# Sort stage pipeline: a sixteen-unit unrolled head, a shorter DVE schedule lag and drain, and reordered ACT record copies for the first units

A Trainium2 kernel in raw Bass, reviewed for correctness before it was run.

## The reference

~~~python
import numpy as np
import jax
import jax.numpy as jnp
def _softmax(x, axis=-1):
    return jax.nn.softmax(x, axis=axis)
def _gelu(x):
    return jax.nn.gelu(x, approximate=True)
def _silu(x):
    return jax.nn.silu(x)
def _sigmoid(x):
    return jax.nn.sigmoid(x)
def _layernorm(x, axis=-1, eps=1e-05):
    m = jnp.mean(x, axis=axis, keepdims=True)
    v = jnp.var(x, axis=axis, keepdims=True)
    return (x - m) / jnp.sqrt(v + eps)
def _scatter_add(tgt, idx, src, axis=0):
    return tgt.at[idx].add(src)
def _segment_sum(src, seg, n):
    return jax.ops.segment_sum(src, seg, n)
kernel_name = 'mk_gnn_resnorm_d1_gnn_r8_e929a3'
def setup_inputs(seed: int=0):
    np.random.seed(seed)
    _w = jnp.asarray
    def _rec_inputs():
        import jax
        import jax.numpy as jnp
        _gk = jax.random.key(seed)
        x = -0.000202 + 1 * jax.random.normal(jax.random.fold_in(_gk, 1), (12500, 64), jnp.float32)
        _s = jax.random.randint(jax.random.fold_in(_gk, 2), (200000,), 0, 12500, jnp.int32)
        _d = jax.random.randint(jax.random.fold_in(_gk, 3), (200000,), 0, 12500, jnp.int32)
        _loop = jnp.arange(12500, dtype=jnp.int32)
        src = jnp.concatenate([_s, _d, _loop])
        dst = jnp.concatenate([_d, _s, _loop])
        _o = jnp.argsort(dst, stable=True)
        src = src[_o]
        dst = dst[_o]
        edge_attr_18 = 0.000175535 + 1.00015 * jax.random.normal(jax.random.fold_in(_gk, 11), (412500, 18), jnp.float32)
        return (x, src, dst, edge_attr_18)
    x, src, dst, edge_attr_18 = _rec_inputs()
    def _L0_gnn_setup():
        import jax, jax.numpy as jnp
        import numpy as np
        N = 12500
        E = 200000
        DIM = 64
        H = 4
        D = 8
        DH = D * H
        VD = DIM // H
        RPE_IN = 18
        key = jax.random.key(seed)
        ks = jax.random.split(key, 12)
        x = jax.random.normal(ks[0], (N, DIM), dtype=jnp.float32)
        edge_index = jax.random.randint(ks[1], (2, E), 0, N, dtype=jnp.int64)
        edge_attr = jax.random.normal(ks[2], (E, RPE_IN), dtype=jnp.float32)
        sc = lambda fan_in: 1.0 / np.sqrt(fan_in)
        qkv_w = jax.random.uniform(ks[3], (DIM, 2 * DH + DIM), jnp.float32, -sc(DIM), sc(DIM))
        qkv_b = jax.random.uniform(ks[4], (2 * DH + DIM,), jnp.float32, -sc(DIM), sc(DIM))
        k_rpe_w = jax.random.uniform(ks[5], (RPE_IN, DH), jnp.float32, -sc(RPE_IN), sc(RPE_IN))
        k_rpe_b = jax.random.uniform(ks[6], (DH,), jnp.float32, -sc(RPE_IN), sc(RPE_IN))
        q_rpe_w = jax.random.uniform(ks[7], (RPE_IN, DH), jnp.float32, -sc(RPE_IN), sc(RPE_IN))
        q_rpe_b = jax.random.uniform(ks[8], (DH,), jnp.float32, -sc(RPE_IN), sc(RPE_IN))
        v_rpe_w = jax.random.uniform(ks[9], (RPE_IN, DIM), jnp.float32, -sc(RPE_IN), sc(RPE_IN))
        v_rpe_b = jax.random.uniform(ks[10], (DIM,), jnp.float32, -sc(RPE_IN), sc(RPE_IN))
        return {'x': x, 'edge_index': edge_index, 'edge_attr': edge_attr, 'qkv_w': qkv_w, 'qkv_b': qkv_b, 'k_rpe_w': k_rpe_w, 'k_rpe_b': k_rpe_b, 'q_rpe_w': q_rpe_w, 'q_rpe_b': q_rpe_b, 'v_rpe_w': v_rpe_w, 'v_rpe_b': v_rpe_b}
    _L0_gnn_all = _L0_gnn_setup()
    _L0_gnn_in = {k: v for k, v in _L0_gnn_all.items() if k in ('qkv_w', 'qkv_b', 'k_rpe_w', 'k_rpe_b', 'q_rpe_w', 'q_rpe_b', 'v_rpe_w', 'v_rpe_b')}
    del _L0_gnn_all
    return {'x': x, 'src': src, 'dst': dst, 'edge_attr_18': edge_attr_18, 'L0_gnn_qkv_w': _L0_gnn_in['qkv_w'], 'L0_gnn_qkv_b': _L0_gnn_in['qkv_b'], 'L0_gnn_k_rpe_w': _L0_gnn_in['k_rpe_w'], 'L0_gnn_k_rpe_b': _L0_gnn_in['k_rpe_b'], 'L0_gnn_q_rpe_w': _L0_gnn_in['q_rpe_w'], 'L0_gnn_q_rpe_b': _L0_gnn_in['q_rpe_b'], 'L0_gnn_v_rpe_w': _L0_gnn_in['v_rpe_w'], 'L0_gnn_v_rpe_b': _L0_gnn_in['v_rpe_b']}
def reference(x, src, dst, edge_attr_18, L0_gnn_qkv_w, L0_gnn_qkv_b, L0_gnn_k_rpe_w, L0_gnn_k_rpe_b, L0_gnn_q_rpe_w, L0_gnn_q_rpe_b, L0_gnn_v_rpe_w, L0_gnn_v_rpe_b):
    import jax
    import jax.numpy as jnp
    def _L0_gnn_ref(x, edge_index, edge_attr, qkv_w, qkv_b, k_rpe_w, k_rpe_b, q_rpe_w, q_rpe_b, v_rpe_w, v_rpe_b):
        import jax, jax.numpy as jnp
        import numpy as np
        N = 12500
        E = 200000
        DIM = 64
        H = 4
        D = 8
        DH = D * H
        VD = DIM // H
        RPE_IN = 18
        n = x.shape[0]
        e = edge_index.shape[1]
        qkv = x @ qkv_w + qkv_b
        q = qkv[:, :DH].reshape(n, H, D)
        k = qkv[:, DH:2 * DH].reshape(n, H, D)
        v = qkv[:, 2 * DH:].reshape(n, H, VD)
        s = edge_index[0]
        t = edge_index[1]
        scale = jnp.float32(D) ** (-0.5)
        qe = q[s] * scale
        qe = qe + (edge_attr @ q_rpe_w + q_rpe_b).reshape(e, H, D)
        ke = k[t] + (edge_attr @ k_rpe_w + k_rpe_b).reshape(e, H, D)
        ve = v[t] + (edge_attr @ v_rpe_w + v_rpe_b).reshape(e, H, VD)
        compat = jnp.einsum('ehd,ehd->eh', qe, ke)
        m = jax.ops.segment_max(compat, s, num_segments=n)
        ex = jnp.exp(compat - m[s])
        den = jax.ops.segment_sum(ex, s, num_segments=n)
        attn = ex / (den[s] + 1e-16)
        msg = (ve * attn[..., None]).reshape(e, DIM)
        out = jax.ops.segment_sum(msg, s, num_segments=n)
        return out
    edge_index = jnp.stack([src, dst])
    x = _layernorm(x + _L0_gnn_ref(x, edge_index, edge_attr_18, L0_gnn_qkv_w, L0_gnn_qkv_b, L0_gnn_k_rpe_w, L0_gnn_k_rpe_b, L0_gnn_q_rpe_w, L0_gnn_q_rpe_b, L0_gnn_v_rpe_w, L0_gnn_v_rpe_b), axis=-1)
    return x
_drawn_inputs = setup_inputs
def setup_inputs(seed=0):
    import zlib
    import numpy as np
    out = dict(_drawn_inputs(seed))
    spreads = {}
    factors = {}
    for name, (base, spread) in spreads.items():
        noise = np.random.default_rng([zlib.crc32(name.encode()), seed]).standard_normal(out[name].shape)
        drawn = base * np.exp(spread * noise) if base else spread * noise
        out[name] = jnp.asarray(drawn.astype(out[name].dtype))
    for name, factor in factors.items():
        out[name] = (out[name] * factor).astype(out[name].dtype)
    return out
~~~

## The kernel before

This version passed the check below.

Parts that the change does not touch are left out, as marked.

~~~python
import math
from contextlib import ExitStack
import numpy as np
import concourse.bass as bass
from concourse import mybir
F32 = mybir.dt.float32
BF16 = mybir.dt.bfloat16
I16 = mybir.dt.int16
I32 = mybir.dt.int32
ALU = mybir.AluOpType
ACT = mybir.ActivationFunctionType
AX = mybir.AxisListType
P = 128
N, E = 12500, 412500
DIM, H, D = 64, 4, 8
DH, VD = H * D, DIM // H
ATTR = 18
NB = math.ceil(N / P)
NN = NB * P
CT = 4
CE = CT * P
NU = 8
NS = 4
NCH = math.ceil(E / (CE * NU)) * NU
EP = NCH * CE
NT = NCH * CT
KV = DH + DIM
REC = KV + H
K0, V0 = H, H + DH
WP = 101
WG = NCH // WP
WIN = 96
K_ROWS = WIN + ATTR + 1
FEAT = KV + DH
BIG = 1.0e30
S0 = 56
SP = 16
SUM = 4
RB = 4
GN = 14
SX = 16
RROWS = EP + S0 + SX
XG = 7
# ... lines 44 to 46 left out
def gnn_kernel(nc, x, xT, src_lin, src_tiles, dst_lin, dst_tiles, attr, qkv_w, qkv_b, k_rpe_w, k_rpe_b,
               q_rpe_w, q_rpe_b, v_rpe_w, v_rpe_b, out):
    id_dram = nc.dram_tensor("id_dram", (NCH, 3, CE), I16, kind="Internal").ap()
    win_dram = nc.dram_tensor("win_dram", (NCH,), I32, kind="Internal").ap()
    over_dram = nc.dram_tensor("over_dram", (NCH,), F32, kind="Internal").ap()
    kv_dram = nc.dram_tensor("kv_dram", (NN, KV), F32, kind="Internal").ap()
    rec_dram = nc.dram_tensor("rec_dram", (RROWS, REC), F32, kind="Internal").ap()
    with ExitStack() as keep:
        def kept(name, shape, dt=F32):
            return keep.enter_context(nc.sbuf_tensor(name, shape, dt))
        T = dict(
# ... lines 58 to 72 left out
        T["lo_f"] = digits.enter_context(nc.sbuf_tensor("lo_f", [P, NT], F32))
        T["hi_f"] = digits.enter_context(nc.sbuf_tensor("hi_f", [P, NT], F32))
        T["src_f"] = digits.enter_context(nc.sbuf_tensor("src_f", [P, NT], F32))
# ... lines 76 to 81 left out
def tables_stage(nc, T, xT, src_lin, src_tiles, dst_lin, qkv_w, qkv_b, k_rpe_w, k_rpe_b,
# ... lines 83 to 88 left out
    GT, PAIRS, NG = 16, 8, 2
    SIGNS = 6
    HPAIRS = (GT - SIGNS) // 2
    GROUPS = NT // GT
    NXG = NB // XG
    with ExitStack() as ctx:
        def sb(name, shape, dt=F32):
            return ctx.enter_context(nc.sbuf_tensor(name, shape, dt))
        def sem(name):
            return ctx.enter_context(nc.semaphore(name))
# ... lines 99 to 111 left out
        over = sb("over", [WP, WG])
        over_row = sb("over_row", [1, NCH])
        flag_f = sb("flag_f", [1, 1])
        ones = sb("ones", [P, NB])
# ... lines 116 to 129 left out
        ps_hist = ctx.enter_context(nc.psum_tensor("ps_hist", [P, 512], F32))
        ps_sign = ctx.enter_context(nc.psum_tensor("ps_sign", [P, 512], F32))
        ps_half = ctx.enter_context(nc.psum_tensor("ps_half", [P, 512], F32))
        ps_row = ctx.enter_context(nc.psum_tensor("ps_row", [P, 512], F32))
        ps_x = [ctx.enter_context(nc.psum_tensor(f"ps_x{i}", [P, 8, P], F32)) for i in range(2)]
        src_in, srcl_in, dst_in = sem("src_in"), sem("srcl_in"), sem("dst_in")
        w_zero, w_in, wq_in, x_ones = sem("w_zero"), sem("w_in"), sem("wq_in"), sem("x_ones")
        iotas, consts, diag = sem("iotas"), sem("consts"), sem("diag")
        steps = sem("steps")
        lo_made, lo_out = sem("lo_made"), sem("lo_out")
        loc_made, loc_out = sem("loc_made"), sem("loc_out")
# ... lines 141 to 154 left out
        def _(sp):
# ... lines 156 to 186 left out
            def table_out(g, i):
                sp.wait_ge(kv_made, g + 1)
                sp.dma_start(kv_dram[bass.ds(g * XG * P, XG * P), :].rearrange("(b p) f -> p b f", p=P),
                             kvt[i][:, :, :]).then_inc(kv_out[i], 16)
            with sp.Fori(0, NXG // 2 - 1) as it:
                for i in range(2):
                    sp.wait_ge(x_done, 2 * it + i + 1)
                    sp.dma_start(xt[i][0:DIM, :], xT[:, bass.ds((2 * it + 2 + i) * XG * P, XG * P)]).then_inc(x_in[i], 16)
                    table_out(2 * it + i, i)
            for i in range(2):
                table_out(NXG - 2 + i, i)
# ... lines 198 to 218 left out
        def _(dve):
            n = 0
            def step(ins):
                nonlocal n
                n += 1
                ins.then_inc(steps, 1)
                dve.wait_ge(steps, n)
            dve.memset(xt[0][DIM:DIM + 1, :], 1.0).then_inc(x_ones, 1)
            dve.memset(xt[1][DIM:DIM + 1, :], 1.0).then_inc(x_ones, 1)
# ... lines 228 to 245 left out
            def one_hots(g, i):
                def tiles(t, pairs, n):
                    return t[:, bass.ds(GT * g, 2 * pairs)].rearrange("p (k a t) -> p k a t", a=1, t=2).broadcast_to((P, pairs, n, 2))
                dve.wait_ge(tallied, g + 1)
                dve.tensor_tensor(h_lo[i][:, :, :, :], value[:, :, :].unsqueeze(1).broadcast_to((P, PAIRS, P, 2)), tiles(lo_w, PAIRS, P),
# ... lines 251 to 253 left out
            FIRST = 12
            with dve.Fori(0, FIRST // NG) as it:
                for i in range(NG):
                    one_hots(NG * it + i, i)
            dve.wait_ge(dst_in, 32)
            step(dve.tensor_reduce(win_f[:, :], dst_l[:, :, :], AX.X, ALU.min))
# ... lines 260 to 263 left out
            for g in range(WG):
                dve.tensor_scalar(dst_loc[:, g, :], dst_l[:, g, :], win_f[:, g:g + 1], None,
                                  ALU.subtract).then_inc(loc_made, 1)
            dve.wait_ge(srcl_in, 32)
# ... lines 268 to 270 left out
            dve.tensor_copy(src_lin16[:, :, :], srcl_i[:, :, :]).then_inc(lo_made, 1)
            with dve.Fori(FIRST // NG, GROUPS // NG - 1) as it:
                for i in range(NG):
                    one_hots(NG * it + i, i)
            dve.wait_ge(win_in, 32)
            step(dve.reduce_max(flag_f[:, :], over_row[:, :], AX.X))
# ... lines 277 to 290 left out
            step(dve.tensor_sub(incl[:, NB - 1:NB], incl[:, NB - 1:NB], deg[:, NB - 1:NB]))
            step(dve.tensor_scalar(base[:, :], incl[:, :], row_base[:, 0:1], None, ALU.add))
            dve.wait_ge(loc_made, WG)
            dve.wait_ge(flag_made, 1)
# ... lines 295 to 297 left out
        def _(pe):
            pe.sem_inc(tallied, NG)
            pe.wait_ge(consts, 5)
            for ps in (ps_hist, ps_sign):
                nc.tensor.matmul(ps[:, 0:NB + 1], zeros[:, :], zeros[:, 0:NB + 1], start=True, stop=False,
                                 skip_group_check=True)
            def tally(g, i):
                pe.wait_ge(one_rows, g + 1)
                for k in range(GT - SIGNS):
                    nc.tensor.matmul(ps_hist[:, 0:NB], h_lo[i][:, k // 2, :, k % 2], h_hi[i][:, k // 2, :, k % 2],
                                     start=False, stop=False, skip_group_check=True)
                pe.wait_ge(hi_signs, g + 1)
                for k in range(GT - SIGNS, GT):
                    last = nc.tensor.matmul(ps_sign[:, 0:NB + 1], h_lo[i][:, k // 2, :, k % 2], s_hi[i][:, k - (GT - SIGNS), :],
                                            start=False, stop=False, skip_group_check=True)
                last.then_inc(tallied, 1)
            pe.wait_ge(wq_in, 32)
            with pe.Fori(0, NXG // 2) as it:
                for i in range(2):
                    for b in range(XG):
                        tally(2 * XG * it + XG * i + b, (XG * i + b) % NG)
                        if b == 0:
                            pe.wait_ge(x_in[i], 16 * it + 16)
                            pe.wait_ge(q_read, 2 * it + i + 1)
                        last = nc.tensor.matmul(ps_x[i][:, b, :], xt[i][:, b * P:(b + 1) * P], w_qkv[:, :],
                                                start=True, stop=True)
                    last.then_inc(x_done, 1)
            with pe.Fori(NB // NG, GROUPS // NG) as it:
                for i in range(NG):
                    tally(NG * it + i, i)
            pe.wait_ge(sums_made, 1)
            pe.wait_ge(diag, 4)
            nc.tensor.matmul(ps_row[:, 0:1], later[:, :], incl[:, NB - 1:NB], start=True,
                             stop=True).then_inc(rows_summed, 1)
        @block.scalar
        def _(act):
# ... lines 334 to 355 left out
            def groups_of(xg, i, turn, before):
                for b in range(XG):
                    higher(XG * xg + b, (XG * i + b) % NG)
                    if b == 1 and before:
                        tables(xg - 1, (i - 1) % 2, turn + (i - 1) // 2)
            groups_of(0, 0, 0, False)
            with act.Fori(0, NXG // 2 - 1) as it:
                groups_of(2 * it + 1, 1, it, True)
                groups_of(2 * it + 2, 0, it + 1, True)
            groups_of(NXG - 1, 1, NXG // 2 - 1, True)
            with act.Fori(NB // NG, NB // NG + 1) as it:
                for i in range(NG):
                    higher(NG * it + i, i)
            tables(NXG - 1, 1, NXG // 2 - 1)
            with act.Fori(NB // NG + 1, GROUPS // NG) as it:
                for i in range(NG):
                    higher(NG * it + i, i)
def sort_stage(nc, T, x, attr, dst_tiles, id_dram, kv_dram, rec_dram):
    iota_p, ident, later = (T[k] for k in ("iota_p", "ident", "later"))
    lo_f, hi_f, src_f, base, w_attr, win_row, flag = (T[k] for k in ("lo_f", "hi_f", "src_f", "base", "w_attr", "win_row", "flag"))
    deg, y, more = (T[k] for k in ("deg", "y", "more"))
    with ExitStack() as ctx:
        def sb(name, shape, dt=F32):
            return ctx.enter_context(nc.sbuf_tensor(name, shape, dt))
        def sem(name):
            return ctx.enter_context(nc.semaphore(name))
# ... lines 382 to 393 left out
        more_dram = nc.dram_tensor("more_dram", (NB,), I32, kind="Internal").ap()
# ... lines 395 to 397 left out
        ident_b = sb("ident_b", [P, P], BF16)
        ones_b = sb("ones_b", [P, P], BF16)
        number_b = sb("number_b", [P, P], BF16)
        later_b = sb("later_b", [P, P], BF16)
        one = sb("one", [P, 1])
        rank = [sb(f"rank{c}", [P, CT]) for c in range(NU)]
        first = [sb(f"first{c}", [P, CT]) for c in range(NU)]
        place_i = [sb(f"place_i{c}", [P, CT], I32) for c in range(NU)]
        recs = [sb(f"recs{c}", [P, CT, REC + DH]) for c in range(NU)]
        qk = [sb(f"qk{i}", [P, CT, DH]) for i in range(NS)]
        def pb(name, shape):
            return ctx.enter_context(nc.psum_tensor(name, shape, F32))
        ps_const = ctx.enter_context(nc.psum_tensor("ps_const", [P, 8, P], BF16))
        ps_cnt = pb("ps_cnt", [P, 512])
        ps_feat = [pb(f"ps_feat{i}", [P, CT, FEAT]) for i in range(2)]
        ps_look = [pb(f"ps_look{c}", [P, CT, P]) for c in range(NS)]
        slots_set, dst_in = [sem(f"slot_set{c}") for c in range(NU)], sem("sort_dst_in")
        biases = sem("biases")
        const_in, consts_up = sem("const_in"), sem("consts_up")
        deg_up, more_steps, more_made, more_out, last_in = (sem(n) for n in ("deg_up", "more_steps", "more_made", "more_out", "last_in"))
        loaded = [sem(f"loaded{c}") for c in range(NU)]
        lo_hotT_made, dst_hotT_made, hots_made, ranked = sem("lo_hotT_made"), sem("dst_hotT_made"), sem("hots_made"), sem("ranked")
        lo_off, dst_off = sem("lo_off"), sem("dst_off")
        kv_got = [sem(f"kv_got{c}") for c in range(NU)]
        gathers = sem("kv_gathers")
        feats, kv_copied, dotted, filled, totalled = sem("feats"), sem("kv_copied"), sem("dotted"), sem("filled"), sem("totalled")
        counted, table_ready, looked, placed = sem("counted"), sem("table_ready"), sem("looked"), sem("placed")
        scattered = [sem(f"scattered{c}") for c in range(NU)]
        units_sent = sem("units_sent")
        LOADS = {False: 16 * 3, True: 16 * 2}
        def steps(eng, step):
            for u in range(NU):
                step(u, u, 0)
            with eng.Fori(1, NCH // NU - 1) as it:
                for j in range(NU):
                    step(NU * it + j, j, it)
            for u in range(NCH - NU, NCH):
                step(u, u % NU, u // NU)
        def starts(u, n):
            return isinstance(u, int) and u < n
        def ends(u, n):
            return isinstance(u, int) and u >= NCH - n
        def slot(j, turn, back):
            return (j - back) % NU, turn + (j - back) // NU
        def load_loop(sp, general):
            if general:
                sp.dma_start(dst_i[:, :], dst_tiles).then_inc(dst_in, 16)
            def step(u, j, turn):
                if starts(u, NU):
                    sp.wait_ge(slots_set[j], 2)
                else:
                    sp.wait_ge(ranked, u - NU + 1)
                    sp.wait_ge(feats, u - NU + 1)
                at_u = bass.ds(u, 1)
                sp.dma_start(edge_in[j][WIN:WIN + ATTR, :].rearrange("a (j e) -> a j e", j=CT),
                             attr[at_u, :, :].rearrange("u (j a) e -> a (u j) e", j=CT)).then_inc(loaded[j], 16)
                sp.dma_start(ids_b[j][:, :, :], id_dram[at_u, :, :].partition_broadcast(P).rearrange("p a k e -> p (a k) e")).then_inc(loaded[j], 16)
                if not general:
                    w = sp.value_load(win_row[0:1, at_u], min_val=0, max_val=NN - WIN)
                    sp.dma_start(w_in[j][0:WIN, 0:KV], kv_dram[bass.ds(w, WIN), :]).then_inc(loaded[j], 16)
            steps(sp, step)
        def send_loop(pool, general):
            def gather(u, j, turn):
                pool.wait_ge(dst_hotT_made, u + 1)
                pool.sem_inc(gathers, 1)
                for m in range(CT):
                    pool.indirect_dma_start(kvg[j % NS][:, m, :], None, kv_dram,
                                            bass.IndirectOffsetOnAxis(dst_x[j][:, m:m + 1], 0)).then_inc(kv_got[j], 16)
            def send(u, j):
                pool.wait_ge(filled, u + 1)
                pool.wait_ge(totalled, u + 1)
                pool.sem_inc(units_sent, 1)
                for m in range(CT):
                    pool.indirect_dma_start(rec_dram[:, :], bass.IndirectOffsetOnAxis(place_i[j][:, m:m + 1], 0),
                                            recs[j][:, m, 0:REC], None).then_inc(scattered[j], 16)
            def step(u, j, turn):
                if general:
# ... lines 475 to 477 left out
                if not starts(u, LAG):
                    send(u - LAG, slot(j, turn, LAG)[0])
            LAG = 4
            steps(pool, step)
            for u in range(NCH - LAG, NCH):
                send(u, u % NU)
            for j in range(NU):
                pool.wait_ge(scattered[j], 16 * CT * (NCH // NU))
        def vector_loop(dve, general):
            def at_dst(u, j):
                if general:
                    dve.tensor_copy(dst_x[j][:, :], dst_i[:, bass.ds(u * CT, CT)]).then_inc(dst_hotT_made, 1)
            def hots(u, j):
                tiles = bass.ds(u * CT, CT)
                dve.tensor_tensor(lo_hot[j][:, :, :], lo_f[:, tiles].unsqueeze(2).broadcast_to((P, CT, P)),
                                  ps_const[:, 0:1, :].broadcast_to((P, CT, P)), ALU.is_equal)
                dve.tensor_tensor(hi_hot[j][:, :, :], hi_f[:, tiles].unsqueeze(2).broadcast_to((P, CT, NB)),
                                  ps_const[:, 0:1, 0:NB].broadcast_to((P, CT, NB)), ALU.is_equal).then_inc(hots_made, 1)
            def ranks(u, j, turn):
                if not starts(u, NS):
                    dve.wait_ge(ranked, u - NS + 1)
                dve.wait_ge(loaded[j], LOADS[general] * turn + LOADS[general])
                for m in range(CT):
                    before, junk = P * (m + 1), P * (m * (m + 1) // 2)
                    last = dve.scalar_tensor_tensor(
                        matches[j % NS][:, junk:junk + before], ids_b[j][:, 1, 0:before], src_f[:, bass.ds(u * CT + m, 1)],
                        ps_const[:, CT - m:CT + 1, :].rearrange("p a e -> p (a e)"),
                        ALU.is_equal, ALU.mult, accum_out=rank[j][:, m:m + 1])
                last.then_inc(ranked, 1)
            def pick(u, j, m):
                if m == 0:
                    dve.wait_ge(looked, u + 1)
                ins = dve.tensor_tensor_reduce(
                    out=picked[j % NS][:, m, :], in0=hi_hot[j][:, m, :], in1=ps_look[j % NS][:, m, 0:NB], scale=1.0, scalar=0.0,
                    op0=ALU.mult, op1=ALU.add, accum_out=first[j][:, m:m + 1])
                if m == CT - 1:
                    ins.then_inc(placed, 1)
            def place(u, j):
                dve.wait_ge(kv_copied, u + 1)
                dve.wait_ge(placed, u + 1)
                dve.wait_ge(ranked, u + 1)
                dve.tensor_tensor(place_i[j][:, :], first[j][:, :], rank[j][:, :], ALU.add).then_inc(filled, 1)
                dve.tensor_tensor(qk[j % NS][:, :, :], recs[j][:, :, REC:REC + DH], recs[j][:, :, K0:V0], ALU.mult).then_inc(dotted, 1)
            def total(u, j):
                dve.wait_ge(dotted, u + 1)
                dve.tensor_reduce(recs[j][:, :, 0:H], qk[j % NS][:, :, :].rearrange("p j (h d) -> p j h d", h=H),
                                  AX.X, ALU.add).then_inc(totalled, 1)
            def step(u, j, turn):
                if isinstance(u, int) and u < NU:
                    now = {1: (0, 0, 0), 2: (1, 1, 1), 3: (2, 2, 2), 4: (3, 3, 3), 5: (4, None, None), 6: (5, 4, None)}.get(u, (None,) * 3)
                else:
                    now = tuple(u - n if not isinstance(u, int) or u - n < NCH else None for n in (2, 3, 4))
                ahead, ahead_turn = slot(j, turn, -2)
                slots = [slot(j, turn, u - k if isinstance(u, int) and k is not None else n)[0] for n, k in zip((2, 3, 4), now)]
                picks, placing, totals = now
                if picks is not None:
                    for m in range(CT):
                        pick(picks, slots[0], m)
                if placing is not None:
                    place(placing, slots[1])
                if not ends(u, 2):
                    at_dst(u + 2, ahead)
                    hots(u + 2, ahead)
                if totals is not None:
                    total(totals, slots[2])
                if not ends(u, 2):
                    ranks(u + 2, ahead, ahead_turn)
            if general:
                dve.wait_ge(dst_in, 16)
            for u in range(2):
                at_dst(u, u)
                hots(u, u)
                ranks(u, u, 0)
            steps(dve, step)
            for u in range(NCH, NCH + 4):
                step(u, u % NU, u // NU)
        def tensor_loop(pe, general):
            def step(u, j, turn):
                pe.wait_ge(hots_made, u + 1)
                pe.wait_ge(table_ready, u + 1)
                for m in range(CT):
                    last = nc.tensor.matmul(ps_cnt[:, 0:NB], lo_hot[j][:, m, :], hi_hot[j][:, m, :], start=False, stop=False,
                                            skip_group_check=True)
                last.then_inc(counted, 1)
                pe.wait_ge(lo_hotT_made, u + 1)
                if not starts(u, NS):
                    pe.wait_ge(placed, u - NS + 1)
                elif u == 1:
                    pe.wait_ge(more_steps, 1)
                for m in range(CT):
                    last = nc.tensor.matmul(ps_look[j % NS][:, m, 0:NB], lo_hotT[j % NS][:, P * m:P * (m + 1)], free_rec[j % 2][:, :],
                                            start=True, stop=True)
                last.then_inc(looked, 1)
                pe.wait_ge(loaded[j], LOADS[general] * turn + LOADS[general])
                if general:
                    pe.wait_ge(kv_got[j], 16 * CT * turn + 16 * CT)
                else:
                    pe.wait_ge(dst_hotT_made, u + 1)
                if not starts(u, 2):
                    pe.wait_ge(kv_copied, u - 1)
                for m in range(CT):
                    tile = slice(P * m, P * (m + 1))
                    if general:
                        nc.tensor.matmul(ps_feat[j % 2][:, m, :], edge_in[j][WIN:K_ROWS, tile], w_in[j][WIN:K_ROWS, :],
                                         start=True, stop=False)
                        last = nc.tensor.matmul(ps_feat[j % 2][:, m, 0:KV], ident[:, :], kvg[j % NS][:, m, :], start=False, stop=True)
                    else:
                        last = nc.tensor.matmul(ps_feat[j % 2][:, m, :], edge_in[j][0:K_ROWS, tile], w_in[j][0:K_ROWS, :],
                                                start=True, stop=True)
                last.then_inc(feats, 1)
            steps(pe, step)
        def scalar_loop(act, general):
            def records(u, j, turn):
                act.wait_ge(feats, u + 1)
                if not starts(u, NU):
                    act.wait_ge(scattered[j], 16 * CT * turn)
                act.activation(recs[j][:, :, K0:REC + DH], ps_feat[j % 2][:, :, :], ACT.Copy).then_inc(kv_copied, 1)
            def offsets(u, j, turn):
                act.wait_ge(loaded[j], LOADS[general] * turn + LOADS[general])
                if not starts(u, NS):
                    act.wait_ge(looked, u - NS + 1)
                act.activation(lo_hotT[j % NS][:, :], ids_b[j][:, 0, :], ACT.Abs, bias=minus_p[:, 0:1]).then_inc(lo_off, 1)
                if not general:
                    act.activation(edge_in[j][0:WIN, :], ids_b[j][0:WIN, 2, :], ACT.Abs, bias=minus_p[0:WIN, 0:1]).then_inc(dst_off, 1)
            def turned(u, j):
                act.wait_ge(lo_off, u + 1)
                act.activation(lo_hotT[j % NS][:, :], lo_hotT[j % NS][:, :], ACT.Relu, scale=-1.0, bias=one[:, 0:1]).then_inc(lo_hotT_made, 1)
                if not general:
                    act.wait_ge(dst_off, u + 1)
                    act.activation(edge_in[j][0:WIN, :], edge_in[j][0:WIN, :], ACT.Relu, scale=-1.0,
                                   bias=one[0:WIN, 0:1]).then_inc(dst_hotT_made, 1)
            def step(u, j, turn):
                ahead, ahead_turn = slot(j, turn, -2)
                if not ends(u, 2):
                    offsets(u + 2, ahead, ahead_turn)
                act.wait_ge(counted, u + 1)
                act.activation(free_rec[(j + 1) % 2][:, :], ps_cnt[:, 0:NB], ACT.Copy).then_inc(table_ready, 1)
                if not ends(u, 2):
                    turned(u + 2, ahead)
                if not starts(u, 1):
                    before, before_turn = slot(j, turn, 1)
                    records(u - 1, before, before_turn)
            for u in range(2):
                offsets(u, u, 0)
                turned(u, u)
            steps(act, step)
            records(NCH - 1, (NCH - 1) % NU, NCH // NU - 1)
        def both_ways(eng, loop):
            general = eng.value_load(flag[0:1, 0:1], min_val=0, max_val=1)
            with eng.If(general < 1):
                loop(eng, False)
            with eng.Else():
                loop(eng, True)
        block = ctx.enter_context(nc.Block())
        @block.sync
        def _(sp):
            both_ways(sp, load_loop)
            sp.wait_ge(more_made, 1)
            sp.dma_start(more_dram.rearrange("(b a) -> b a", a=1), more_i[:, :]).then_inc(more_out, 16)
            sp.dma_start(y[:, :, :], x.rearrange("(b p) f -> p b f", p=P)).then_inc(last_in, 16)
            sp.wait_ge(more_out, 16)
            sp.dma_start(more[:, :], row_of(more_dram)).then_inc(last_in, 16)
            sp.wait_ge(last_in, 32)
        @block.gpsimd
        def _(pool):
            for c in range(1, NU):
                pool.memset(edge_in[c][WIN:P, :], 1.0).then_inc(slots_set[c], 1)
                pool.wait_ge(slots_set[c], 1)
                pool.tensor_copy(w_in[c][:, :], w_attr[:, :]).then_inc(slots_set[c], 1)
                pool.wait_ge(slots_set[c], 2)
            both_ways(pool, send_loop)
        @block.vector
        def _(dve):
            dve.memset(edge_in[0][WIN:P, :], 1.0).then_inc(slots_set[0], 1)
            dve.tensor_copy(w_in[0][:, :], w_attr[:, :]).then_inc(slots_set[0], 1)
            dve.tensor_scalar(minus_p[:, :], iota_p[:, :], -1.0, None, ALU.mult).then_inc(biases, 1)
            dve.memset(one[:, :], 1.0).then_inc(biases, 1)
            dve.tensor_copy(ident_b[:, :], ident[:, :]).then_inc(const_in, 1)
# ... lines 656 to 665 left out
            dve.wait_ge(more_steps, 3)
            dve.tensor_single_scalar(more_i[:, :], more_i[:, :], int(math.log2(SX)), ALU.arith_shift_right).then_inc(more_made, 1)
            both_ways(dve, vector_loop)
        @block.tensor
        def _(pe):
            nc.tensor.matmul(ps_cnt[:, 0:NB], ident[:, :], base[:, :], start=True, stop=False, skip_group_check=True)
            nc.tensor.transpose(ps_look[1][0:NB, 0, :], deg[:, :], ident[:, :]).then_inc(deg_up, 1)
            pe.wait_ge(const_in, 4)
# ... lines 674 to 682 left out
def attend_stage(nc, T, rec_dram, out):
    iota_f, ident, q_tab, base, deg, y, more = (T[k] for k in ("iota_f", "ident", "q_tab", "base", "deg", "y", "more"))
    with ExitStack() as ctx:
        def sb(name, shape, dt=F32):
            return ctx.enter_context(nc.sbuf_tensor(name, shape, dt))
        def sem(name):
            return ctx.enter_context(nc.semaphore(name))
        def pb(name, shape):
            return ctx.enter_context(nc.psum_tensor(name, shape, F32))
# ... lines 692 to 722 left out
        ps_sum = [pb(f"ps_sum{i}", [P, 2 * SUM, DIM]) for i in range(2)]
        ends, eps_set, rooted, normed, y_out = sem("ends"), sem("eps_set"), sem("rooted"), sem("normed"), sem("y_out")
        averaged, squared, centred = sem("averaged"), sem("squared"), sem("centred")
        rec_in = [sem(f"rec_in{i}") for i in range(RB)]
# ... lines 727 to 734 left out
        MORE = 16
        SH = (S0 - SP) // 2
        def steps(eng, step):
            for b in range(2):
                step(b, b, 0)
            with eng.Fori(0, (NB - 2 - RB) // RB) as it:
                for j in range(RB):
                    step(RB * it + 2 + j, 2 + j, it)
            for b in range(NB - RB, NB):
                step(b, b % RB, b // RB)
        def is_last(b, n):
            return isinstance(b, int) and b >= NB - n
        def is_first(b, n):
            return isinstance(b, int) and b < n
        def by_head(t):
            return t.rearrange("p (h d) -> p h d", h=H)
        def further(eng, b, passes, one):
            m = eng.value_load(more[0:1, bass.ds(b, 1)], min_val=0, max_val=EP)
            with eng.If(m > 0):
                with eng.Fori(0, m):
                    one(eng.snap(passes))
                    eng.reg_add(passes, passes, 1)
        def count(eng, name):
            passes = eng.alloc_register(name)
            eng.reg_mov(passes, 0)
            return passes
        block = ctx.enter_context(nc.Block())
        @block.sync
# ... lines 763 to 771 left out
        def _(pool):
            def gather(r, b):
                pool.tensor_copy(idx[r][:, :], start_i[:, bass.ds(b, 1)]).then_inc(idx_made, 1)
                pool.wait_ge(idx_made, b + 1)
                pool.sem_inc(gathers, 1)
                pool.indirect_dma_start(rec[r][:, :, :].rearrange("p s f -> p (s f)"), None, rec_dram[:, :],
                                        bass.IndirectOffsetOnAxis(idx[r][:, 0:1], 0)).then_inc(rec_in[r], 16)
            def edge_part(r, b, turn):
# ... lines 780 to 815 left out
            def gather_more(done):
                pool.wait_ge(xi_made, done + 1)
                pool.sem_inc(gathers, 1)
                pool.indirect_dma_start(rec_x[:, :, :].rearrange("p s f -> p (s f)"), None, rec_dram[:, :],
                                        bass.IndirectOffsetOnAxis(idx_x[:, 0:1], 0)).then_inc(xr_in, 16)
            pool.sem_inc(added, 2)
# ... lines 822 to 826 left out
            passes = count(pool, "pool_passes")
            steps(pool, step)
            for b in range(NB - 2, NB):
                further(pool, b, passes, gather_more)
                add_on(b, b)
        @block.tensor
        def _(pe):
            def step(b, j, turn):
# ... lines 835 to 840 left out
                last.then_inc(summed, 1)
            steps(pe, step)
        @block.vector
        def _(dve):
            n = 0
            def end(ins):
                nonlocal n
                n += 1
                ins.then_inc(ends, 1)
                dve.wait_ge(ends, n)
            dve.memset(eps[:, :], 1e-5).then_inc(eps_set, 1)
            dve.memset(tiny[:, :], 1e-16).then_inc(eps_set, 1)
# ... lines 853 to 857 left out
            def logit_ops(b, j, turn):
                r, i = j % RB, j % 2
                lg = ps_lg[i][:, :, 0:S0]
                def dot():
                    dve.wait_ge(rec_in[r], 16 * turn + 16)
                    dve.wait_ge(q_up, b + 1)
                    dve.tensor_tensor(qk[i][:, :, :], rec[r][:, :, K0:V0], ps_q[i][:, 0:DH].unsqueeze(1).broadcast_to((P, S0, DH)),
                                      ALU.mult).then_inc(qk_made, 1)
                def total():
                    dve.wait_ge(qk_made, b + 1)
                    dve.tensor_reduce(lg.rearrange("p h s -> p s h"), qk[i][:, :, :].rearrange("p s (h d) -> p s h d", h=H), AX.X,
# ... lines 869 to 873 left out
                def top():
                    dve.wait_ge(with_known, b + 1)
                    dve.tensor_reduce(neg[r][:, :], ps_lg[i][:, :, 0:S0 + 1], AX.X, ALU.max, negate=True).then_inc(topped, 1)
                return dot, total, edge, top
            def sum_ops(b, j):
                r, i = j % RB, j % 2
# ... lines 880 to 884 left out
                def more():
                    further(dve, b, passes, lambda done: one_more(b, r, i, done))
                def invert():
                    dve.wait_ge(den_safe, b + 1)
                    dve.reciprocal(den[r][:, :], den[r][:, :]).then_inc(den_inv, 1)
                return gather_sums, more, invert
            def one_more(b, r, i, done):
                kx = 0
# ... lines 893 to 908 left out
                chain(dve.tensor_tensor(lg_x[:, :, :], lg_x[:, :, :], past_x[:, :].unsqueeze(1).broadcast_to((P, H, SX)), ALU.add))
                chain(dve.tensor_reduce(neg_x[:, :], lg_x[:, :, :], AX.X, ALU.max, negate=True))
                chain(dve.tensor_tensor(neg_x[:, :], neg_x[:, :], neg[r][:, :], ALU.min))
                dve.tensor_tensor(fall[:, :], neg_x[:, :], neg[r][:, :], ALU.subtract).then_inc(x_maxed, 1)
# ... lines 913 to 923 left out
            def step(b, j, turn):
                r, i = j % RB, j % 2
                nothing = lambda: None
                dot, total, edge, top = (nothing,) * 4 if is_last(b, 1) else logit_ops(b + 1, j + 1, turn + (j + 1) // RB)
                gather_sums, more, invert = (nothing,) * 3 if is_first(b, 2) else sum_ops(b - 2, j - 2)
                gather_sums()
                dot()
                more()
                dve.wait_ge(prob_copied, b + 1)
                products_of_values(dve, rec[r], ps_prob[i][:, :, 0:SH], msg[i], 0, SH)
                total()
                invert()
                products_of_values(dve, rec[r], ps_prob[i][:, :, SH:2 * SH], msg[i], SH, 2 * SH).then_inc(dve_spent, 1)
# ... lines 937 to 959 left out
        def _(act):
            def query(b, j):
                if not is_first(b, 2):
                    act.wait_ge(qk_made, b - 1)
                act.activation(ps_q[j % 2][:, 0:DH], q_tab[:, bass.ds(b, 1), :].rearrange("p a f -> p (a f)"), ACT.Copy).then_inc(q_up, 1)
            def exps(p, logits, negated, total, done):
                for h in range(H):
                    last = act.activation(p[:, h, :], logits[:, h, :], ACT.Exp, bias=negated[:, h:h + 1],
# ... lines 968 to 1009 left out
            act.activation(rstd[:, :], rstd[:, :], ACT.Sqrt, bias=eps[:, 0:1], scale=1.0 / DIM).then_inc(rooted, 1)
def products_of_values(eng, rec, prob, msg, s0, s1):
    return eng.tensor_tensor(
        msg[:, s0:s1, :].rearrange("p s (h d) -> p s h d", h=H),
        rec[:, s0:s1, V0:REC].rearrange("p s (h d) -> p s h d", h=H),
        prob.rearrange("p h s -> p s h").unsqueeze(3).broadcast_to((P, s1 - s0, H, VD)), ALU.mult)
def kernel(x, src, dst, edge_attr_18, L0_gnn_qkv_w, L0_gnn_qkv_b, L0_gnn_k_rpe_w, L0_gnn_k_rpe_b,
# ... lines 1017 to 1038 left out
    for name, a in arrays.items():
        a = np.ascontiguousarray(a)
        feed[f"in_{name}"] = a
        args.append(nc.dram_tensor(f"in_{name}", a.shape, mybir.dt.from_np(a.dtype), kind="ExternalInput").ap())
    args.append(nc.dram_tensor("out_y", (N, DIM), F32, kind="ExternalOutput").ap())
# ... lines 1044 to 1047 left out
~~~

## The change

The change shortens the sort stage's pipeline. VectorE now places a unit two steps behind the current one and totals it three behind, where it was three and four, so the drain after the last unit needs three extra steps in place of four. The first sixteen units are unrolled with a hand-written VectorE order that keeps units tightly coupled and then widens to the steady-state lag. ScalarE copies the first three units' records in their own step, so that the early `place` calls are not left waiting.

~~~diff
--- before.py
+++ after.py
@@ -424,18 +424,19 @@
         counted, table_ready, looked, placed = sem("counted"), sem("table_ready"), sem("looked"), sem("placed")
         scattered = [sem(f"scattered{c}") for c in range(NU)]
         units_sent = sem("units_sent")
         LOADS = {False: 16 * 3, True: 16 * 2}
-        def steps(eng, step):
-            for u in range(NU):
-                step(u, u, 0)
-            with eng.Fori(1, NCH // NU - 1) as it:
+        HEAD = 2 * NU
+        def steps(eng, step, head=True):
+            for u in range(HEAD if head else 0):
+                step(u, u % NU, u // NU)
+            with eng.Fori(HEAD // NU, NCH // NU - 1) as it:
                 for j in range(NU):
                     step(NU * it + j, j, it)
             for u in range(NCH - NU, NCH):
                 step(u, u % NU, u // NU)
-        def starts(u, n):
-            return isinstance(u, int) and u < n
+        def starts(u, n, first=0):
+            return isinstance(u, int) and first <= u < n
         def ends(u, n):
             return isinstance(u, int) and u >= NCH - n
         def slot(j, turn, back):
             return (j - back) % NU, turn + (j - back) // NU
@@ -521,36 +522,54 @@
             def total(u, j):
                 dve.wait_ge(dotted, u + 1)
                 dve.tensor_reduce(recs[j][:, :, 0:H], qk[j % NS][:, :, :].rearrange("p j (h d) -> p j h d", h=H),
                                   AX.X, ALU.add).then_inc(totalled, 1)
+            def picks(u, j):
+                for m in range(CT):
+                    pick(u, j, m)
+            def prepare(u, j):
+                at_dst(u, j)
+                hots(u, j)
             def step(u, j, turn):
-                if isinstance(u, int) and u < NU:
-                    now = {1: (0, 0, 0), 2: (1, 1, 1), 3: (2, 2, 2), 4: (3, 3, 3), 5: (4, None, None), 6: (5, 4, None)}.get(u, (None,) * 3)
-                else:
-                    now = tuple(u - n if not isinstance(u, int) or u - n < NCH else None for n in (2, 3, 4))
-                ahead, ahead_turn = slot(j, turn, -2)
-                slots = [slot(j, turn, u - k if isinstance(u, int) and k is not None else n)[0] for n, k in zip((2, 3, 4), now)]
-                picks, placing, totals = now
-                if picks is not None:
-                    for m in range(CT):
-                        pick(picks, slots[0], m)
-                if placing is not None:
-                    place(placing, slots[1])
+                at = lambda back: slot(j, turn, back)[0]
+                if not starts(u, NCH + 2, NCH):
+                    picks(u - 2, at(2))
+                total(u - 3, at(3))
                 if not ends(u, 2):
-                    at_dst(u + 2, ahead)
-                    hots(u + 2, ahead)
-                if totals is not None:
-                    total(totals, slots[2])
+                    ranks(u + 2, *slot(j, turn, -2))
+                if not starts(u, NCH + 2, NCH):
+                    place(u - 2, at(2))
                 if not ends(u, 2):
-                    ranks(u + 2, ahead, ahead_turn)
+                    prepare(u + 2, at(-2))
+            def head():
+                prepare(0, 0)
+                ranks(0, 0, 0)
+                prepare(1, 1)
+                at = lambda u: u % NU
+                for u in range(HEAD - 4):
+                    picks(u, at(u))
+                    place(u, at(u))
+                    total(u, at(u))
+                    ranks(u + 1, at(u + 1), (u + 1) // NU)
+                    prepare(u + 2, at(u + 2))
+                u = HEAD - 4
+                picks(u, at(u))
+                ranks(u + 1, at(u + 1), (u + 1) // NU)
+                place(u, at(u))
+                for v in (u + 2, u + 3):
+                    ranks(v, at(v), v // NU)
+                    prepare(v, at(v))
+                total(u, at(u))
+                picks(u + 1, at(u + 1))
+                for v in (u + 4, u + 5):
+                    ranks(v, at(v), v // NU)
+                    prepare(v, at(v))
+                place(u + 1, at(u + 1))
             if general:
                 dve.wait_ge(dst_in, 16)
-            for u in range(2):
-                at_dst(u, u)
-                hots(u, u)
-                ranks(u, u, 0)
-            steps(dve, step)
-            for u in range(NCH, NCH + 4):
+            head()
+            steps(dve, step, False)
+            for u in range(NCH, NCH + 3):
                 step(u, u % NU, u // NU)
         def tensor_loop(pe, general):
             def step(u, j, turn):
                 pe.wait_ge(hots_made, u + 1)
@@ -607,15 +626,19 @@
                     act.activation(edge_in[j][0:WIN, :], edge_in[j][0:WIN, :], ACT.Relu, scale=-1.0,
                                    bias=one[0:WIN, 0:1]).then_inc(dst_hotT_made, 1)
             def step(u, j, turn):
                 ahead, ahead_turn = slot(j, turn, -2)
-                if not ends(u, 2):
+                soon = starts(u, 3)
+                if not ends(u, 2) and not soon:
                     offsets(u + 2, ahead, ahead_turn)
                 act.wait_ge(counted, u + 1)
                 act.activation(free_rec[(j + 1) % 2][:, :], ps_cnt[:, 0:NB], ACT.Copy).then_inc(table_ready, 1)
+                if soon:
+                    records(u, j, turn)
+                    offsets(u + 2, ahead, ahead_turn)
                 if not ends(u, 2):
                     turned(u + 2, ahead)
-                if not starts(u, 1):
+                if not starts(u, 4):
                     before, before_turn = slot(j, turn, 1)
                     records(u - 1, before, before_turn)
             for u in range(2):
                 offsets(u, u, 0)
~~~

## The check

The check is the build for the chip, then a run in the instruction-level simulator with its race detector on. The run must end, and the outputs must be finite and agree with the reference within bounds. The ways it can end:

A. it passes
B. a data race: two accesses to the same memory (SBUF, PSUM or DRAM) that nothing orders, a PSUM bank conflict among them
C. a semaphore race: a wait that different increments can meet, or an increment or clear that is not ordered with a wait and can change what the wait sees
D. deadlock or hang: instructions wait on each other for ever, whether the build finds the cycle, the simulator stops, or the run times out
E. NaN or inf turns up in an output or on the way
F. wrong values: finite, but they differ from the reference by more than the check allows
G. a read of memory that was never written or still holds another tile's data, or an access out of bounds
H. the build refuses the kernel: no space, an operand or instruction that the hardware rules do not allow, or a check of the builder such as low-precision accumulation
I. the chip stops the program with an error

## The review, before the run

Constants: NCH = 808, NU = 8, NS = 4, CT = 4, HEAD = 16. `Fori(2, 100)` covers units 16 to 799 and the tail covers 800 to 807. VectorE then runs extra steps 808, 809 and 810.

**Head and hand-over.** The `range(HEAD - 4)` loop leaves picks, place and total done for 0..11, ranks for 0..12 and prepare for 0..13. The code for u = 12 adds picks 12 and 13, place 12 and 13, total 12, ranks to 17 and prepare to 17. Step 16 then does picks 14, total 13, ranks 18, place 14 and prepare 18. Nothing is missed or doubled.

**ScalarE.** Steps 0 to 2 do records 0 to 2. Step 3 does none, because `starts(u, 4)` holds, and step 4 does records 3. `records(u)` waits for `feats` u + 1, which needs `dst_hotT_made` u + 1. With `general` false, that comes from the prologue or from `turned` two steps earlier; with `general` true it comes from VectorE's `prepare`. There is no cycle.

**Steady-state liveness.** `place(u - 2)` needs `kv_copied` u - 1, from ACT step u - 1. That step waits for `counted` u, hence `hots_made` u, from `prepare(u - 1)` in DVE step u - 3. `records` waits for the scatter eight units back, whose `total` is already done. This is safe.

**Buffer reuse.**
- `lo_hot` and `hi_hot`: slot v is rewritten after a `looked` wait that covers the count of v - 8.
- `place_i` and `recs`: ordered through `scattered`, `records`, then `kv_copied`.
- `qk`: the total of v - 4 precedes the picks of v on VectorE, and `place` waits for their `placed` v + 1 before it overwrites the slot; `total` waits on `dotted`.
- `matches`: guarded by the `ranked` wait, four back.
- `ids_b` and `edge_in`: reloads wait for `ranked` and `feats`, eight back.

**PSUM.** `ps_look` is held by `placed` u - 3, `ps_cnt` by `table_ready`, and `ps_feat` by `kv_copied` u - 1. Each of these arrays fills a whole 2 KiB bank. No new conflict appears.

**Drain, the least trusted place.** The steps after NCH should still pick and place 806 and 807, at u = 808 and 809, and only total at u = 810. The guard is `if not starts(u, NCH + 2, NCH):`, and `starts` now returns `first <= u < n`.
- For a loop index, or an integer up to 807, it is False, so picks and place run. Step 807 handles unit 805.
- u = 808: 808 <= 808 < 810 is True, so `picks(806)` and `place(806)` are skipped. `total(805)` waits for `dotted` 806, which holds because 806 places (0..805) have run.
- u = 809: the guard is True again, so unit 807 is skipped. `total(806)` executes `dve.wait_ge(dotted, u + 1)` with the value 807. Only `place` increments `dotted`, once per unit on this same engine, and it stays at 806.
- u = 810: the guard is False, so `picks(808)` would wait for `looked` 809, while PE produces only 808.

The guard is inverted over the drain range: it skips the two steps that have work and admits the one that has none.

VectorE therefore stops at step 809 on its own semaphore. GpSimd stops in `send(806)`, waiting for `filled` 807, which is also 806. The final `scattered` waits are never reached. PE can finish, since its last `placed` wait is for 804. ACT can finish, since records 807 needs only the scatter of 799. Neither of them can raise `dotted`. Both values of `general` use this same path.

**Does anything fail sooner?** The operand shapes, dtypes and instructions are unchanged, and the slot index for 808 is valid, so the build has nothing new to refuse. The earlier traffic showed no unordered pair. Each changed compute semaphore is still incremented by one engine in order. Numerics are untouched, and the run never reaches the attend stage.

Chances: A 3%, B 3%, C 1%, D 89%, E 0.5%, F 1.5%, G 1%, H 0.5%, I 0.5%.

Forecast: D.

## The result

The version deadlocked.

~~~text
DeadlockException: Deadlock detected!
simulate(): machine quiescent with 15 timeline(s) still parked — deadlock:
  core 0 I-11536: parked on DeviceAcquire { device: Engine { engine: DVE, component: WAIT_STAGE }, role: OTHER, parts: DeviceParts { mask: 65535, mode: 0 } }
  core 0 I-11537: parked on DeviceAcquire { device: Engine { engine: DVE, component: WAIT_STAGE }, role: OTHER, parts: DeviceParts { mask: 65535, mode: 0 } }
  core 0 I-11538: parked on DeviceAcquire { device: Engine { engine: DVE, component: WAIT_STAGE }, role: OTHER, parts: DeviceParts { mask: 65535, mode: 0 } }
  core 0 I-11539: parked on DeviceAcquire { device: Engine { engine: DVE, component: WAIT_STAGE }, role: OTHER, parts: DeviceParts { mask: 65535, mode: 0 } }
  core 0 I-3108: parked on SemWait { wait: SyncWait { sync_type: semaphore, id: 180, ant_name: Some("filled"), wait_mode: sem_ge_imm, wait_value: Some(807), wait_reg: None }, receive_overhead_ns: 8 }
  core 0 I-5049: parked on SemWait { wait: SyncWait { sync_type: semaphore, id: 179, ant_name: Some("dotted"), wait_mode: sem_ge_imm, wait_value: Some(807), wait_reg: None }, receive_overhead_ns: 7 }
  core 0 I-5051: parked on DeviceAcquire { device: Engine { engine: DVE, component: WAIT_STAGE }, role: OTHER, parts: DeviceParts { mask: 65535, mode: 0 } }
  core 0 I-5052: parked on DeviceAcquire { device: Engine { engine: DVE, component: WAIT_STAGE }, role: OTHER, parts: DeviceParts { mask: 65535, mode: 0 } }
  core 0 I-5053: parked on DeviceAcquire { device: Engine { engine: DVE, component: WAIT_STAGE }, role: OTHER, parts: DeviceParts { mask: 65535, mode: 0 } }
  core 0 I-5054: parked on DeviceAcquire { device: Engine { engine: DVE, component: WAIT_STAGE }, role: OTHER, parts: DeviceParts { mask: 65535, mode: 0 } }
  core 0 I-8264: parked on SemWait { wait: SyncWait { sync_type: semaphore, id: 97, ant_name: Some("barrier_Pool_Activation_PE_DVE_SP_release"), wait_mode: sem_ge_imm, wait_value: Some(1), wait_reg: None }, receive_overhead_ns: 4 }
  core 0 I-8266: parked on SemWait { wait: SyncWait { sync_type: semaphore, id: 97, ant_name: Some("barrier_Pool_Activation_PE_DVE_SP_release"), wait_mode: sem_ge_imm, wait_value: Some(1), wait_reg: None }, receive_overhead_ns: 12 }
  core 0 I-8270: parked on SemWait { wait: SyncWait { sync_type: semaphore, id: 97, ant_name: Some("barrier_Pool_Activation_PE_DVE_SP_release"), wait_mode: sem_ge_imm, wait_value: Some(1), wait_reg: None }, receive_overhead_ns: 0 }
  Core 0: DVE waits for an instruction of its own.
  The program has branches, so an instruction said to be still to come may never run.
[cut]
~~~

## The repair

A later version passed the same check. Against the failing version:

~~~diff
--- before.py
+++ after.py
@@ -428,20 +428,20 @@
         HEAD = 2 * NU
         def steps(eng, step, head=True):
             for u in range(HEAD if head else 0):
                 step(u, u % NU, u // NU)
             with eng.Fori(HEAD // NU, NCH // NU - 1) as it:
                 for j in range(NU):
                     step(NU * it + j, j, it)
             for u in range(NCH - NU, NCH):
                 step(u, u % NU, u // NU)
-        def starts(u, n, first=0):
-            return isinstance(u, int) and first <= u < n
+        def starts(u, n):
+            return isinstance(u, int) and u < n
         def ends(u, n):
             return isinstance(u, int) and u >= NCH - n
         def slot(j, turn, back):
             return (j - back) % NU, turn + (j - back) // NU
         def load_loop(sp, general):
             if general:
                 sp.dma_start(dst_i[:, :], dst_tiles).then_inc(dst_in, 16)
             def step(u, j, turn):
                 if starts(u, NU):
@@ -525,24 +525,24 @@
                                   AX.X, ALU.add).then_inc(totalled, 1)
             def picks(u, j):
                 for m in range(CT):
                     pick(u, j, m)
             def prepare(u, j):
                 at_dst(u, j)
                 hots(u, j)
             def step(u, j, turn):
                 at = lambda back: slot(j, turn, back)[0]
-                if not starts(u, NCH + 2, NCH):
+                if not ends(u, -2):
                     picks(u - 2, at(2))
                 total(u - 3, at(3))
                 if not ends(u, 2):
                     ranks(u + 2, *slot(j, turn, -2))
-                if not starts(u, NCH + 2, NCH):
+                if not ends(u, -2):
                     place(u - 2, at(2))
                 if not ends(u, 2):
                     prepare(u + 2, at(-2))
             def head():
                 prepare(0, 0)
                 ranks(0, 0, 0)
                 prepare(1, 1)
                 at = lambda u: u % NU
                 for u in range(HEAD - 4):
~~~

## Which parts matter

Each of these was run through the same check:

- only the part of the repair at lines 534 to 534 (from `if not starts(u, NCH + 2, NCH):`) of the failing version: deadlocked, as before
- only the part of the repair at lines 539 to 539 (from `if not starts(u, NCH + 2, NCH):`) of the failing version: deadlocked, as before
- the repair without its part at lines 437 to 438 (from `def starts(u, n, first=0):`) of the failing version: passed the check

## Why

The fault is the guard around the last two units in VectorE's `step`. It reads `if not starts(u, NCH + 2, NCH):` and stands once before `picks(u - 2, at(2))` and once before `place(u - 2, at(2))`.

`starts` now returns `isinstance(u, int) and first <= u < n`. With `NCH` = 808 it is True exactly for u = 808 and u = 809, and the `not` skips the body there. These are the two drain steps that still have units 806 and 807 to pick and place. At u = 810, where nothing is left, the guard lets the body through.

On VectorE, in code order:

- Step 807 picks and places unit 805. `place` has then run for units 0 to 805, so `dotted` and `filled` stand at 806.
- Step 808 skips `picks(806)` and `place(806)`. `total(805)` waits for `dotted` 806 and passes.
- Step 809 skips unit 807 as well. `total(806)` executes `dve.wait_ge(dotted, u + 1)` with the value 807 and parks.

`dotted` is incremented only in `place`, on VectorE itself. `place(806)` should have come one step earlier and was never emitted for that step. The only `place` left in this loop is the stray `place(808)` of step 810. It stands behind the parked wait on the same engine, and behind `picks(808)`, which would wait for `looked` 809 when TensorE makes 808. VectorE thus waits for itself.

The tool shows this wait: `dotted`, `wait_value: Some(807)`. It also shows `filled` with 807. That is GpSimd in `send(806)`, at `pool.wait_ge(filled, u + 1)`. It is a consequence, since `filled` is raised only by `place` on VectorE. The three waits on the barrier release fit the other three engines having finished their loops, but the message does not name them.

The repair replaces both guards with `if not ends(u, -2):`. For an integer, `ends(u, -2)` means u >= 810. Steps 808 and 809 therefore pick and place 806 and 807, and step 810 does only `total(807)`. `dotted`, `filled` and `totalled` all reach 808. This cures the fault, because the missing work is now done and the run passes with correct outputs.

The runs of parts show that both guard lines are needed. With only line 534 repaired, `place` is still skipped, and by the code `total(806)` again finds `dotted` at 806. With only line 539 repaired, `place(806)` runs, but it waits for `placed` 807 while `picks` has raised `placed` only to 806. Both runs deadlocked. Their messages are not shown, so the exact waits there are read from the code.

Restoring the old signature of `starts` at lines 437 to 438 has nothing to do with the cure. The repair without that part passed. The extra parameter only gave the wrong guard its form.

The hand-written head, the new lag and the reordered ScalarE records stayed in the passing version unchanged, so they are not the fault.

The evidence does not settle which branch of `both_ways` ran; both contain the same guards. It also does not identify the instructions I-11536 to I-11539, or which instruction is meant by `DVE waits for an instruction of its own`.

## On a chip

The chip would hang as well: no instruction that can still run raises `dotted` or `filled` to 807, so VectorE and GpSimd would wait until the execute times out. This rests on the code's counts and on the Trainium skill's "Debugging Trainium Hangs", which names unsatisfiable semaphore waits as a usual cause of kernel-level hangs; no chip run is shown.

## The review in hindsight

The review was right. The deciding step was evaluating the drain guard at each of its three integers instead of reading it as "the last steps": "u = 808: 808 <= 808 < 810 is True, so `picks(806)` and `place(806)` are skipped." It then counted `dotted` to 806 against the wait for 807 and placed both on VectorE, which is the parked wait the tool printed. It also named GpSimd's wait for `filled` 807 in `send(806)`, and judged that TensorE and ScalarE could finish.

Its count over the head, ending with picks 14 and total 13 at step 16, kept the hand-written schedule from being taken for the cause. The repaired version passed with that schedule unchanged. No real flaw in the argument shows.

## What to carry to other kernels

When a software pipeline's lag or drain changes, evaluate every guard at each drain index and write down which units each stage has then handled; a range test under a `not` can skip exactly the steps it was meant to keep. Compare the final count of each semaphore with the largest value any engine waits for. If producer and consumer stages have separate guards over the same range, correct them together: here repairing either one alone still deadlocked.
